# A change to a kernel

A Trainium2 kernel in raw Bass. Each change is traced through the code before it is run; then its result is given, and at the end why.

## The inputs

From the reference program:

~~~python
kernel_name = 'mk_gnn_preln_d2_gnn_r32_6c996a'
~~~

The reference program's inputs, by name, type and shape:

~~~text
x: float32 [50000, 160]
src: int32 [25000]
dst: int32 [25000]
edge_attr_16: float32 [25000, 16]
edge_attr_3: float32 [25000, 3]
edge_attr_4: float32 [25000, 4]
edge_attr_64: float32 [25000, 64]
node_vec1: float32 [50000, 1]
L0_gnn_gamma_s: float32 [64]
L0_gnn_beta_s: float32 [64]
L0_gnn_gamma_v: float32 [32]
L0_gnn_Ws_src: float32 [64, 64]
L0_gnn_Wv_src: float32 [32, 32]
L0_gnn_Ws_dst: float32 [64, 64]
L0_gnn_Wv_dst: float32 [32, 32]
L0_gnn_W_rbf: float32 [16, 224]
L0_gnn_W_alpha: float32 [96, 64]
L0_gnn_alpha_dot: float32 [1, 4, 16]
L0_gnn_Ws_val: float32 [96, 64]
L0_gnn_Wv_val: float32 [128, 32]
L0_gnn_Wg: float32 [64, 32]
L0_gnn_w2_ss: float32 [64]
L0_gnn_w2_sv: float32 [64]
L0_gnn_w2_vs: float32 [32]
L0_gnn_w2_vv0: float32 [32]
L0_gnn_w2_vv1: float32 [32]
L0_gnn_Ws_vlin: float32 [96, 64]
L0_gnn_Wv_vlin: float32 [128, 32]
L0_gnn_Wps: float32 [64, 64]
L0_gnn_Wpv: float32 [32, 32]
L1_gnn_ln1_w0: float32 [64]
L1_gnn_ln1_b0: float32 [64]
L1_gnn_ln1_w1: float32 [32]
L1_gnn_ln2_w0: float32 [64]
L1_gnn_ln2_b0: float32 [64]
L1_gnn_ln2_w1: float32 [32]
L1_gnn_msrc_ws: float32 [64, 64]
L1_gnn_msrc_wv: float32 [32, 32]
L1_gnn_mdst_ws: float32 [64, 64]
L1_gnn_mdst_bs: float32 [64]
L1_gnn_mdst_wv: float32 [32, 32]
L1_gnn_rw1: float32 [64, 64]
L1_gnn_rb1: float32 [64]
L1_gnn_rg1: float32 [64]
L1_gnn_rbe1: float32 [64]
L1_gnn_rw2: float32 [64, 64]
L1_gnn_rb2: float32 [64]
L1_gnn_rg2: float32 [64]
L1_gnn_rbe2: float32 [64]
L1_gnn_rw3: float32 [64, 224]
L1_gnn_roff: float32 [224]
L1_gnn_lin_ws: float32 [96, 128]
L1_gnn_lin_bs: float32 [128]
L1_gnn_lin_wv: float32 [128, 32]
L1_gnn_alpha_dot: float32 [8, 8]
L1_gnn_proj_ws: float32 [64, 64]
L1_gnn_proj_bs: float32 [64]
L1_gnn_proj_wv: float32 [32, 32]
L1_gnn_f1_ws: float32 [64, 192]
L1_gnn_f1_bs: float32 [192]
L1_gnn_f1_wv: float32 [32, 64]
L1_gnn_f2_ws: float32 [128, 64]
L1_gnn_f2_bs: float32 [64]
L1_gnn_f2_wv: float32 [64, 32]
~~~

## The kernel

This version passes the check below. Parts that the changes do not touch are left out, as marked.

~~~python
from contextlib import ExitStack
from itertools import zip_longest
import numpy as np
import concourse.bass as bass
from concourse import mybir
F32 = mybir.dt.float32
I32 = mybir.dt.int32
U32 = mybir.dt.uint32
ALU = mybir.AluOpType
ACT = mybir.ActivationFunctionType
AX_X = mybir.AxisListType.X
P = 128
C0, C1 = 64, 32
CV = 3 * C1
D = C0 + CV
WN = 2 * C0 + 3 * C1
EG = 4
NG = 8
FG = 4
RING = 2
# ... lines 21 to 36 left out
W_ALL = dict(ident=(P, P), low=(P, P))
# ... lines 38 to 46 left out
    def __init__(self, eng, sem, step=0, per_step=0, before=0):
        self.eng, self.sem, self.step, self.per_step, self.before = eng, sem, step, per_step, before
# ... lines 49 to 63 left out
def straight(pieces):
    for _ in pieces:
        pass
# ... lines 67 to 70 left out
def moments(nc, t, stats, n, mean, var, tmp):
# ... lines 72 to 78 left out
    if isinstance(n, int):
        yield
        t.wait(d)
        last = nc.vector.scalar_tensor_tensor(var, tmp[1], 1.0 / n, tmp[2], ALU.mult, ALU.add)
    else:
        yield from link(t, nc.vector.tensor_tensor(tmp[1], tmp[1], n, ALU.mult))
        last = nc.vector.tensor_tensor(var, tmp[1], tmp[2], ALU.add)
    yield from link(t, last)
MOMENTS = 6
def rsqrt(nc, t, y, v, tmp, ready):
    yield from link(t, nc.vector.tensor_scalar(y.bitcast(I32), v.bitcast(I32), -0.5, RSQRT_SEED, ALU.mult, ALU.add))
    for n in range(3):
        yield from link(t, nc.vector.tensor_tensor(tmp, y, y, ALU.mult))
        yield from link(t, nc.vector.scalar_tensor_tensor(tmp, tmp, -0.5, v, ALU.mult, ALU.mult))
        step = nc.vector.scalar_tensor_tensor(y, tmp, 1.5, y, ALU.add, ALU.mult)
# ... lines 94 to 97 left out
def prepare(nc, io, w, flags, T):
    with ExitStack() as ctx:
        sem = lambda n: ctx.enter_context(nc.semaphore(n))
        loaded, vec, pe_done = sem("prep_loaded"), sem("prep_vec"), sem("prep_pe")
        ps = ctx.enter_context(nc.psum_tensor("prep_ps", [P, 3, 512], F32))
# ... lines 103 to 107 left out
        with nc.Block() as block:
# ... lines 109 to 118 left out
            def _(pe):
                pe.wait_ge(loaded, N_IN)
                for n, l in enumerate((a, b)):
                    for k in range(3):
                        last = nc.tensor.matmul(ps[0:1, n, 0:D], l[f"beta{k}"], l[f"in{k}"], start=(k == 0), stop=(k == 2))
                last.then_inc(pe_done, 1)
# ... lines 125 to 128 left out
            def _(dve):
# ... lines 130 to 174 left out
                t.link(v.tensor_scalar(flags["last"][:], dstf[:], dstf[:, T - 1:T], None, ALU.is_equal))
                t.link(v.tensor_tensor(flags["mid"][:], flags["first"][:], flags["last"][:], ALU.max))
                t.link(v.tensor_scalar(flags["mid"][:], flags["mid"][:], -1.0, 1.0, ALU.mult, ALU.add))
                t.link(v.tensor_tensor(end[:], flags["first"][:], flags["last"][:], ALU.mult))
                t.link(v.tensor_tensor(flags["last"][:], flags["last"][:], end[:], ALU.subtract))
# ... lines 180 to 185 left out
def nodes(nc, io, w, N_STEPS):
    with ExitStack() as ctx:
# ... lines 188 to 213 left out
        with nc.Block() as block:
            @block.sync
            def _(sp):
                def load(step, b):
                    sp.dma_start(x[:, b], xs[step]).then_inc(x_in[b], 16)
                def store(step):
                    sp.wait_ge(out_ready, step + 1)
                    sp.dma_start(x1s[step], x1[:]).then_inc(x1_out, 16)
                    sp.wait_ge(gv_ready, step + 1)
                    sp.dma_start(gs[step], g[:]).then_inc(g_out, 16)
                    sp.dma_start(aggs[step], fill[:]).then_inc(fill_out, 16)
                load(0, 0)
                load(1, 1)
                sp.wait_ge(filled, NG)
                with sp.Fori(0, PAIRS - 1) as i:
                    for b in range(2):
                        store(2 * i + b)
                        load(2 * i + b + 2, b)
                store(2 * PAIRS - 2)
                if ODD:
                    load(2 * PAIRS, 0)
                store(2 * PAIRS - 1)
                if ODD:
                    store(2 * PAIRS)
# ... lines 238 to 240 left out
            def act_step(act, step, b):
                act.wait_ge(gv_ready, step)
                act.wait_ge(negm_ready, step + 1)
                for j in range(NG):
                    k = nc.scalar.activation(u[:, j], x[:, b, j], ACT.Relu, bias=negm[:, j:j + 1])
# ... lines 246 to 251 left out
            def dve_step(dve, step, b, half):
# ... lines 253 to 259 left out
                straight(moments(nc, t, stats[:], D, mean[:], var[:], tmps(NG)))
# ... lines 261 to 267 left out
                straight(moments(nc, t, stat2[:, 0], C0, mean2[:], var2[:], tmps(NG)))
                straight(moments(nc, t, stat2[:, 1], CV, mean3[:], var3[:], [tmp[:, i, NG:2 * NG] for i in range(4)]))
# ... lines 270 to 275 left out
                straight(rsqrt(nc, t, flat(r[:]), flat(e[:]), tmp[:, 0], r_ready))
                t.close()
                dve.wait_ge(r_ready, step + 1)
                dve.wait_ge(x1_out, 16 * step)
                for j in range(NG):
                    v.scalar_tensor_tensor(x1[:, j], u[:, j], r[:, 0, j:j + 1], x[:, b, j], ALU.mult, ALU.add)
                dve.wait_ge(g_out, 16 * step)
                for j in range(NG):
                    k = v.tensor_scalar(g[:, j, 0:C0], u[:, j, 0:C0], mean2[:, j:j + 1], r[:, 1, j:j + 1],
                                        ALU.subtract, ALU.mult)
                k.then_inc(out_ready, 1)
            @block.scalar
            def _(act):
                with act.Fori(0, PAIRS) as i:
                    for b in range(2):
                        act_step(act, 2 * i + b, b)
                if ODD:
                    act_step(act, N_STEPS - 1, 0)
            @block.vector
            def _(dve):
                for j in range(NG):
                    nc.vector.tensor_copy(fill[:, j], w["l1"]["fill"]).then_inc(filled, 1)
                with dve.Fori(0, PAIRS) as i:
                    for b in range(2):
                        dve_step(dve, 2 * i + b, b, i)
                if ODD:
                    dve_step(dve, N_STEPS - 1, 0, PAIRS)
class Radial:
    LN = EG + MOMENTS + 1 + RSQRT + 1
    def __init__(self, nc, io, w, ctx, T):
        self.nc, self.io, self.l, self.ident, self.groups = nc, io, w["l1"], w["ident"], T // EG
        sb = lambda n, s: ctx.enter_context(nc.sbuf_tensor("r_" + n, s, F32))
        pb = lambda n, s: ctx.enter_context(nc.psum_tensor("r_" + n, s, F32))
        sem = lambda n: ctx.enter_context(nc.semaphore("r_" + n))
        both = lambda f, n, *a: [f(f"{n}{i}", *a) for i in range(2)]
        self.rad_in = sb("rad_in", [65, EG * P])
# ... lines 312 to 318 stand in the diff
    def copies(self, sp):
        part = lambda m, g: m[:, bass.ds(g * (EG * P), EG * P)]
        def load(g):
            sp.dma_start(self.rad_in[0:64], part(self.io["attr64"], g)).then_inc(self.loaded, 16)
        def store(g):
            sp.wait_ge(self.ht_ready[1], g + 1)
            sp.dma_start(part(self.io["rad"], g), self.h[1][:]).then_inc(self.stored, 16)
        load(0)
        with sp.Fori(0, self.groups - 1) as i:
            sp.wait_ge(self.h_ready[0], i + 1)
            load(i + 1)
            store(i)
        store(self.groups - 1)
        sp.wait_ge(self.stored, 16 * self.groups)
    def hidden(self, pe, g, n):
        pe.wait_ge(self.z_ready[n], g)
        if n == 0:
            pe.wait_ge(self.loaded, 16 * g + 16)
        else:
            pe.wait_ge(self.ht_ready[0], g + 1)
        inp, wt = ((self.rad_in, self.l["r1"]), (self.h[0], self.l["r2"]))[n]
# ... lines 340 to 352 stand in the diff
        if n == 0:
# ... lines 354 to 360 stand in the diff
        self.nc.vector.memset(self.rad_in[64:65], 1.0).then_inc(self.ones_ready, 1)
    def layer_norm(self, dve, g, n):
        v, z, mean, var, factor, tmp = self.nc.vector, self.z[n], self.mean[n], self.var[n], self.factor[n], self.tmp[n]
        t = Tick(dve, self.vec[n], g, self.LN)
        wide = lambda a: a[:].unsqueeze(2).to_broadcast([P, EG, 64])
        dve.wait_ge(self.h_ready[n], g + 1)
        for j in range(EG):
            k = t.mark(v.bn_stats(self.stats[n][:, j], self.hz[n][:, j * 64:(j + 1) * 64]))
        yield
        t.wait(k)
        yield from moments(self.nc, t, self.stats[n][:], 64, mean[:], var[:], [tmp[:, i] for i in range(4)])
        c = t.mark(v.tensor_scalar(var[:], var[:], EPS, None, ALU.add))
        dve.wait_ge(self.zt_ready[n], g)
        t.mark(v.tensor_tensor(z[:], self.hz[n][:, 0:EG * 64].rearrange("p (j c) -> p j c", c=64), wide(mean), ALU.subtract))
        t.wait(c)
        yield from rsqrt(self.nc, t, factor[:], var[:], tmp[:, 0], self.r_ready[n])
        t.close()
        yield
        dve.wait_ge(self.r_ready[n], g + 1)
        v.tensor_tensor(z[:], z[:], wide(factor), ALU.mult).then_inc(self.z_ready[n], 1)
def edges(nc, io, w, flags, T, layer, vals, logits):
    H = (4, 8)[layer]
    SW, VW = C0 // H, C1 // H
    STEPS = T // EG
    KINDS = ("CBA", "BA")[layer]
    U = EG * len(KINDS)
    LAST_KIND = KINDS[0]
    K = 2 * EG
    l = w[("l0", "l1")[layer]]
    table = io[("g", "x1")[layer]]
    RADK = (16, 65)[layer]
    mrow = w[f"mrow{layer}"]
    with ExitStack() as ctx:
        name = lambda n: f"e{layer}_{n}"
        sb = lambda n, s, dt=F32: ctx.enter_context(nc.sbuf_tensor(name(n), s, dt))
        pb = lambda n, s: ctx.enter_context(nc.psum_tensor(name(n), s, F32))
# ... lines 397 to 408 left out
        tp = pb("tp", [P, RING, 512])
        mm = pb("mm", [P, RING, 512])
        o1 = pb("o1", [P, RING, 512])
        if layer == 0:
            normed = rows
            o2 = pb("o2", [P, RING, 512])
# ... lines 415 to 441 left out
        def kinds_at(g):
            return "".join(k for k in KINDS if 0 <= g - LAG[k] < STEPS)
        def units_before(g):
            return EG * sum(len(kinds_at(i)) for i in range(g))
        def groups(i, start):
# ... lines 447 to 450 left out
        LOOPED = range(DEPTH - 1, STEPS if layer == 0 else STEPS - 1)
        def run_steps(run, body):
            first = lambda g: kinds_at(g)[0] if kinds_at(g) else None
            for g in range(LOOPED.start):
                body(groups(g, 0), units_before(g), kinds_at(g), True, first(g + 1))
            with run.Fori(0, len(LOOPED)) as i:
                body(groups(i, LOOPED.start), i * U + units_before(LOOPED.start), KINDS, True, KINDS[0])
            for g in range(LOOPED.stop, STEPS + DEPTH - 1):
                body(groups(g, 0), units_before(g), kinds_at(g), False, first(g + 1))
        def units(kinds):
            return [(k, j) for j in range(EG) for k in kinds]
        with nc.Block() as block:
            @block.sync
            def _(sp):
                def load(g):
                    if layer == 0:
                        sp.dma_start(rad_in[:], io["attr16"][:, bass.ds(g * (EG * P), EG * P)]).then_inc(rad_ready, 16)
                    else:
                        sp.dma_start(rad_in[0:64], io["rad"][:, bass.ds(g * (EG * P), EG * P)]).then_inc(rad_ready, 16)
                if layer == 1:
                    sp.dma_start(edge_vec[:], io["attr3"]).then_inc(y_ready, 16)
                load(0)
                with sp.Fori(0, STEPS - 1) as g:
                    sp.wait_ge(mm_ready["A"], EG * g + EG + TWO)
                    load(g + 1)
            @block.gpsimd
            def _(pool):
# ... lines 478 to 481 left out
                with pool.Fori(0, STEPS) as g:
# ... lines 483 to 498 left out
            def _(pe):
# ... lines 500 to 503 left out
                def turn(g, j, kind, n, slot):
                    pe.wait_ge(tp_moved, n + 1)
                    if kind == "A":
                        if layer == 0:
                            pe.wait_ge(gathered[j], 32 * g + 32)
                        else:
                            pe.wait_ge(ns_ready, K * g + 2 * j + 2)
                            pe.wait_ge(nv_ready, K * g + 2 * j + 2)
                        src, cuts = normed[:, 2 * j:2 * j + 2].rearrange("p s c -> p (s c)"), (0, 128, 256, 320)
                    elif kind == "B":
                        pe.wait_ge(prod_ready, EG * g + j + 1 + TWO)
                        src, cuts = prod[:, j], (0, 128, 256, 352)
                    else:
                        pe.wait_ge(val_ready, EG * g + j + 1 + TWO)
                        src, cuts = val[:, j], (0, 128, 224)
                    for c in range(len(cuts) - 1):
                        m = cuts[c + 1] - cuts[c]
                        last = nc.tensor.transpose(tp[0:m, slot, c * P:(c + 1) * P], src[:, cuts[c]:cuts[c + 1]], w["ident"])
                    last.then_inc(tp_ready[kind], 1)
                def multiply(g, j, kind, n):
# ... lines 524 to 526 left out
                    if kind == "A":
# ... lines 528 to 535 left out
                        last = nc.tensor.matmul(o[:, D:D + WN], rad_in[:, j * P:(j + 1) * P], l["rad"], start=True, stop=True)
                    elif kind == "B":
# ... lines 538 to 544 left out
                        last = nc.tensor.matmul(o[:, B0 + CV:B0 + 2 * CV + 2 * C1], T2[0:CV], l["third"], start=False, stop=True,
                                                skip_group_check=True)
                    else:
# ... lines 548 to 550 left out
                        last = nc.tensor.matmul(o[:, 160:416], T1[0:CV], l["out1"], start=True, stop=True)
                    last.then_inc(mm_ready[kind], 1)
                def body(at, base, kinds, norm, ahead):
                    todo = units(kinds)
                    for i, (kind, j) in enumerate(todo):
                        if i + 1 < len(todo):
                            k, jj = todo[i + 1]
                            turn(at[k], jj, k, base + (i + 1), (i + 1) % RING)
                        elif ahead:
                            turn(next_group(at, ahead), 0, ahead, base + len(todo), 0)
                        multiply(at[kind], j, kind, base + i)
                turn(0, 0, "A", 0, 0)
                run_steps(pe, body)
            @block.scalar
            def _(act):
# ... lines 566 to 568 left out
                def move(g, j, kind, n, slot):
                    cols = (2 if kind == "C" else 3) * P
                    act.wait_ge(tp_ready[kind], EG * g + j + 1 + EG)
                    act.wait_ge(mm_ready[kind], EG * g + j + 1)
                    nc.scalar.copy(turned[:, KINDS.index(kind), j % RING, 0:cols], tp[:, slot, 0:cols]).then_inc(tp_moved, 1)
# ... lines 574 to 594 left out
                def relu(g):
                    act.wait_ge(negm_ready, g + 1)
                    act.wait_ge(ns_ready, K * g)
                    for k in range(K):
                        nc.scalar.activation(u[:, k], rows[:, k], ACT.Relu, bias=negm[:, k:k + 1]).then_inc(u_ready, 1)
# ... lines 600 to 605 left out
                def body(at, base, kinds, norm, ahead):
                    todo = units(kinds)
                    for i, (kind, j) in enumerate(todo):
                        if i + 1 < len(todo):
                            k, jj = todo[i + 1]
                            move(at[k], jj, k, base + (i + 1), (i + 1) % RING)
                        elif ahead:
                            move(next_group(at, ahead), 0, ahead, base + len(todo), 0)
# ... lines 614 to 623 left out
                move(0, 0, "A", 0, 0)
                run_steps(act, body)
            @block.vector
            def _(dve):
# ... lines 628 to 637 left out
                else:
# ... lines 639 to 650 left out
                    straight(rsqrt(nc, t, inverse, length, spare, r_ready))
# ... lines 652 to 686 left out
                def tile(t, at, j, kinds, more):
# ... lines 688 to 692 left out
                    both = [x for x in (c, b) if x]
# ... lines 694 to 707 left out
                    for x in both:
# ... lines 709 to 711 left out
                    for x in both:
                        x.plus()
                        more()
                    for x in both:
# ... lines 716 to 725 left out
                    for z in both:
# ... lines 727 to 807 left out
                def norm_at(g):
                    return layer == 1 and g < STEPS - 1
# ... lines 810 to 812 left out
                def body(at, base, kinds, norm, ahead):
# ... lines 814 to 818 left out
                    if not peeled or g > 0:
                        dve.wait_ge(prod_ready, EG * (min(g, STEPS) if peeled else g) + TWO)
# ... lines 821 to 823 left out
                    hi = min(3, STEPS - g + 2) if peeled else 3
# ... lines 825 to 827 left out
                    for j in range(EG):
# ... lines 829 to 832 left out
                        if norm and layer == 1 and (j == 0 or j == EG - 1):
                            straight(pieces)
# ... lines 835 to 847 left out
                if layer == 1:
                    t = Tick(dve, vec, 0, 0, before)
                    straight(row_moments(t, 0))
                    straight(row_factors(t, 0))
                    assert t.n == NORMS
                    row_scalars(0)
                run_steps(dve, body)
def softmax(nc, w, flags, T, layer, logits):
    H = (4, 8)[layer]
    DEN_EPS = (1e-16, 1e-12)[layer]
    with ExitStack() as ctx:
# ... lines 859 to 876 left out
        with nc.Block() as block:
            @block.tensor
            def _(pe):
                for n in range(3):
                    pe.wait_ge(wide_ready, n + 1)
                    src, out = (keys, keys_t) if n == 0 else (wide, turned)
                    for k in range(2 if n == 0 else 2 * H):
                        last = nc.tensor.transpose(out[:, k], src[:, k], w["ident"])
                    last.then_inc(turned_ready, 1)
# ... lines 886 to 891 left out
            def _(dve):
                v = nc.vector
                t = Tick(dve, vec)
                first, last, mid = flags["first"], flags["last"], flags["mid"]
# ... lines 896 to 908 left out
                if layer == 0:
                    t.mark(v.tensor_copy(flags["tt"][:], eq[:, 1, 1]))
                    t.link(v.tensor_tensor(work[:, 0], eq[:, 1, 1], w["low"], ALU.mult))
# ... lines 912 to 925 left out
                def combine():
                    bc = lambda f: f[:].unsqueeze(2).to_broadcast(ths)
                    t.link(v.tensor_tensor(total[:], total[:], bc(mid), ALU.mult))
                    for q, f in enumerate((first, last)):
# ... lines 930 to 946 left out
                t.link(v.tensor_tensor(fwd[:], fwd[:], ends[:].unsqueeze(2).to_broadcast(ths), ALU.mult))
                for h in range(H):
                    t.mark(v.tensor_tensor_scan(total[:, ::-1, h], flags["nxt"][:, ::-1], fwd[:, ::-1, h], 0.0, ALU.mult, ALU.add))
                t.done()
                t.mark(v.tensor_scalar(edge[:, 0], total[:, 0], open_[:], None, ALU.mult))
                t.link(v.tensor_copy(edge[:, 1], total[:, T - 1]))
                across(3, ALU.mult, eq, ALU.add)
                combine()
                t.link(v.tensor_scalar(total[:], total[:], DEN_EPS, None, ALU.add))
                t.link(v.reciprocal(total[:], total[:]))
                t.link(v.tensor_tensor(logits[:], logits[:], total[:], ALU.mult))
def scatter(nc, io, w, flags, T, layer, vals, alpha):
    H = (4, 8)[layer]
    STEPS = T // EG
    l = w[("l0", "l1")[layer]]
    table = io[("x1", "agg")[layer]]
    with ExitStack() as ctx:
        name = lambda n: f"a{layer}_{n}"
        sb = lambda n, s, dt=F32: ctx.enter_context(nc.sbuf_tensor(name(n), s, dt))
        pb = lambda n, s: ctx.enter_context(nc.psum_tensor(name(n), s, F32))
        sem = lambda n: ctx.enter_context(nc.semaphore(name(n)))
        weighted = sb("weighted", [P, EG, D])
        sums = sb("sums", [P, EG, D])
        merged = sb("merged", [P, D])
        same = sb("same", [P, EG])
        index = sb("index", [P, EG], I32)
        turned = sb("turned", [P, RING, 2 * P])
        rows = sb("rows", [P, EG, D])
        tp, out = pb("tp", [P, RING, 512]), pb("out", [P, RING, 512])
        vec, zeroed, sum_ready, tp_ready = sem("vec"), sem("zeroed"), sem("sum_ready"), sem("tp_ready")
        tp_moved, out_ready, row_ready = sem("tp_moved"), sem("out_ready"), sem("row_ready")
        index_ready, pool_gate = sem("index_ready"), sem("pool_gate")
        written = [sem(f"written{j}") for j in range(EG)]
# ... lines 980 to 985 stand in the diff
                def _(sp):
                    net.copies(sp)
            @block.gpsimd
            def _(pool):
                def hold(s, value):
                    pool.wait_ge(s, value)
                    pool.sem_inc(pool_gate, 1)
                bound = pool.to_reg(io["rows"] - 1)
                with pool.Fori(0, STEPS) as g:
                    for j in range(EG):
                        hold(written[j], 16 * g)
                        nc.gpsimd.tensor_copy(index[:, j:j + 1], flags["row"][:, bass.ds(g * EG + j, 1)]).then_inc(index_ready, 1)
                    for j in range(EG):
                        hold(index_ready, EG * g + j + 1)
                        hold(row_ready, EG * g + j + 1 + RING)
                        nc.gpsimd.indirect_dma_start(table, bass.IndirectOffsetOnAxis(ap=index[:, j:j + 1].bitcast(U32), axis=0),
                                                     rows[:, j], None, bounds_check=bound, oob_is_err=False,
                                                     compute_op=ALU.add).then_inc(written[j], 16)
                for j in range(EG):
                    pool.wait_ge(written[j], 16 * STEPS)
                pool.wait_ge(row_ready, tiles + 1 + RING)
                nc.gpsimd.indirect_dma_start(table, bass.IndirectOffsetOnAxis(ap=flags["tail_at"][:].bitcast(U32), axis=0),
                                             rows[:, 0], None, bounds_check=bound, oob_is_err=False,
                                             compute_op=ALU.add).then_inc(tails_written, 16)
                pool.wait_ge(tails_written, 16)
            @block.tensor
            def _(pe):
                pe.sem_inc(tp_ready, EG)
                def turn(i, j, src):
                    pe.wait_ge(tp_moved, i + 1)
                    for c, (a, b) in enumerate(((0, 128), (128, 160))):
                        last = nc.tensor.transpose(tp[0:b - a, j % RING, c * P:(c + 1) * P], src[:, a:b], w["ident"])
                    last.then_inc(tp_ready, 1)
                def turn_sums(g, j):
                    pe.wait_ge(sum_ready, EG * g + j + 1)
                    turn(EG * g + j, j, sums[:, j])
                def project(i, j):
                    pe.wait_ge(tp_moved, i + 1 + RING)
                    pe.wait_ge(row_ready, i + 1)
                    nc.tensor.matmul(out[:, j % RING, 0:D], turned[:, j % RING, 0:P], l["p0"], start=True, stop=False)
# ... lines 1026 to 1054 stand in the diff
                pe.wait_ge(merged_ready, 1)
                turn(tiles, 0, merged[:])
                project(tiles, 0)
            @block.scalar
            def _(act):
                act.sem_inc(tp_moved, RING)
                act.sem_inc(row_ready, RING)
                def move(i, j):
                    act.wait_ge(tp_ready, i + 1 + EG)
                    nc.scalar.copy(turned[:, j % RING], tp[:, j % RING, 0:2 * P]).then_inc(tp_moved, 1)
                def keep(i, j, uses):
                    act.wait_ge(out_ready, i + 1)
# ... lines 1067 to 1088 stand in the diff
            def _(dve):
                v = nc.vector
                for q in range(RING):
                    v.memset(tp[:, q], 0.0).then_inc(zeroed, 1)
                v.memset(sums[:], 0.0).then_inc(zeroed, 1)
                dve.wait_ge(zeroed, 3)
                def add_up(g, others):
                    t = Tick(dve, vec, g, 2)
                    dve.wait_ge(sum_ready, EG * g)
                    step = bass.ds(g * EG, EG)
                    t.mark(v.tensor_copy(same[:], flags["same"][:, step]))
                    t.mark(v.tensor_tensor(weighted[:].rearrange("p j (h c) -> p j h c", h=H),
                                           vals[:, step, :].rearrange("p j (h c) -> p j h c", h=H),
                                           alpha[:, step, :].unsqueeze(3).to_broadcast([P, EG, H, D // H]), ALU.mult))
                    t.done()
                    t.close()
                    for j in range(EG):
                        if j:
                            dve.wait_ge(sum_ready, EG * g + j)
                        dve.wait_ge(tp_ready, EG * g + j + 1)
                        v.scalar_tensor_tensor(sums[:, j], sums[:, (j - 1) % EG], same[:, j:j + 1], weighted[:, j],
                                               ALU.mult, ALU.add).then_inc(sum_ready, 1)
                        next(others, None)
                    straight(others)
# ... lines 1113 to 1124 stand in the diff
    N2 = 2 * FG
    c = w["ff"]
    FN = FG * P
    with ExitStack() as ctx:
        sb = lambda n, s, dt=F32: ctx.enter_context(nc.sbuf_tensor("f_" + n, s, dt))
        pb = lambda n, s: ctx.enter_context(nc.psum_tensor("f_" + n, s, F32))
        sem = lambda n: ctx.enter_context(nc.semaphore("f_" + n))
        x, agg, a0 = sb("x", [P, 2, N2, D]), sb("agg", [P, 2, N2, D]), sb("a0", [P, 2, N2])
        u, y = sb("u", [P, N2, D]), sb("y", [P, 2, N2, D])
        norm = sb("norm", [P, 2, N2, 161])
        res, a0_kept = sb("res", [P, 2, N2, D]), sb("a0_kept", [P, 2, N2])
        stats, stat2 = sb("stats", [P, N2, 6]), sb("stat2", [P, 2, N2, 6])
        mean, negm, var = sb("mean", [P, N2]), sb("negm", [P, N2]), sb("var", [P, N2])
        share = sb("share", [P, 2 * N2])
        mean2, var2 = sb("mean2", [P, 2, N2]), sb("var2", [P, 2, N2])
        r, r2, tmp = sb("r", [P, N2]), sb("r2", [P, 2, N2]), sb("tmp", [P, 4, 2 * N2])
        sT, vT = sb("sT", [65, 2, FN]), sb("vT", [CV, 2, FN])
        hid, gate = sb("hid", [P, 2, FN]), sb("gate", [P, 2, FN])
        f0, f1 = sb("f0", [P, 2, FN]), sb("f1", [65, 2, FN])
        o = sb("o", [P, 2, FG, D])
        pS, pV = pb("pS", [65, FN]), pb("pV", [CV, FN])
        pH, pG, p0, p1 = pb("pH", [P, FN]), pb("pG", [P, FN]), pb("p0", [P, FN]), pb("p1", [64, FN])
        pO = pb("pO", [P, 2, 512])
        x_in, o_out = [sem("x_in0"), sem("x_in1")], [sem("o_out0"), sem("o_out1")]
        vec, negm_ready, u_ready, r_ready, y_ready = sem("vec"), sem("negm_ready"), sem("u_ready"), sem("r_ready"), sem("y_ready")
        scale_ready, ns_ready, nv_ready, res_ready = sem("scale_ready"), sem("ns_ready"), sem("nv_ready"), sem("res_ready")
        s_turned, v_turned, s_moved, v_moved = sem("s_turned"), sem("v_turned"), sem("s_moved"), sem("v_moved")
        g_mm, hid_mm, fv_mm, hid_ready, gate_ready = sem("g_mm"), sem("hid_mm"), sem("fv_mm"), sem("hid_ready"), sem("gate_ready")
        f_ready, o_mm, o_ready, gate_pe, pool_gate = sem("f_ready"), sem("o_mm"), sem("o_ready"), sem("gate_pe"), sem("pool_gate")
        grp = lambda a: a.rearrange("(g p j) c -> g p j c", p=P, j=N2)
        xs, aggs, outs = grp(io["x1"]), grp(io["agg"]), grp(io["out"])
        a0s = io["a0"].rearrange("(g p j) c -> g p (j c)", p=P, j=N2)
        FRONT = N2 + MOMENTS + 1 + RSQRT + 2 * N2 + (MOMENTS + 1) + 3 + RSQRT + 1
        HALVES = 2 * STEPS
        def known(n, low, high=STEPS):
            return isinstance(n, int) and low <= n < high
        assert STEPS % 2 and STEPS > 4
        def steps(run, step, peeled=0):
            step(0, 0, True, False, False)
            step(1, 1, True, True, False)
            pairs = (STEPS - 3) // 2
            if pairs > peeled:
                with run.Fori(0, pairs - peeled) as i:
                    step(2 * i + 2, 0, True, True, True)
                    step(2 * i + 3, 1, True, True, True)
            for s in range(2 * (pairs - peeled) + 2, STEPS - 1):
                step(s, s % 2, True, True, True)
            step(STEPS - 1, 0, False, True, True)
        with nc.Block() as block:
            @block.sync
            def _(sp):
                def load(s, b):
                    sp.dma_start(x[:, b], xs[s]).then_inc(x_in[b], 16)
                    sp.dma_start(agg[:, b], aggs[s]).then_inc(x_in[b], 16)
                    sp.dma_start(a0[:, b], a0s[s]).then_inc(x_in[b], 16)
                def store(k, step, h, slot):
                    sp.wait_ge(o_ready, FG * (k + 1))
                    sp.dma_start(outs[step][:, h * FG:(h + 1) * FG], o[:, slot]).then_inc(o_out[slot], 16)
                def step(s, b, front, back, more):
                    if not known(s, STEPS - 2):
                        sp.wait_ge(res_ready, s + 1)
                        load(s + 2, b)
                    if more:
                        store(2 * s - 3, s - 2, 1, 1)
                    if back:
                        store(2 * s - 2, s - 1, 0, 0)
                load(0, 0)
                load(1, 1)
                steps(sp, step, 1)
                store(HALVES - 3, STEPS - 2, 1, 1)
                store(HALVES - 2, STEPS - 1, 0, 0)
                store(HALVES - 1, STEPS - 1, 1, 1)
                for slot in range(2):
                    sp.wait_ge(o_out[slot], 16 * STEPS)
# ... lines 1199 to 1203 left out
                def step(s, b, front, back, more):
                    hold(ns_ready, N2 * (s + 1))
                    if back:
                        hold(o_ready, FG * (2 * s - 2))
                    nc.gpsimd.tensor_copy(a0_kept[:, b], a0[:, b])
                    nc.gpsimd.tensor_tensor(res[:, b], x[:, b], y[:, b], ALU.add).then_inc(res_ready, 1)
                steps(pool, step)
            @block.vector
            def _(dve):
# ... lines 1213 to 1272 left out
                def step(s, b, front, back, more):
                    t = Tick(dve, vec, s + 1, FRONT)
                    n, o = s + 1, 1 - b
                    earlier = outputs(2 * s - 3, s - 2, b, 1, s - 2) if more else iter(())
                    later = outputs(2 * s - 2, s - 1, o, 0, s - 1) if back else iter(())
                    if front:
                        among(first_moments(t, n, o, (s + 1) // 2 if known(s, 0) else nth[b]), earlier)
                    straight(earlier)
                    if front:
                        if back:
                            dve.wait_ge(res_ready, s)
                        sums(n, o)
                    if back:
                        gated(2 * s - 1, 1)
                    if front:
                        sum_moments(t, n, o)
                        among(factors(t, n, o), later)
                    straight(later)
                    gated(2 * s, 0)
                    if front:
                        scalars(n, o)
# ... lines 1294 to 1300 left out
                straight(first_moments(t, 0, 0, 0))
                sums(0, 0)
                sum_moments(t, 0, 0)
                straight(factors(t, 0, 0))
# ... lines 1305 to 1308 left out
                with dve.Fori(0, (STEPS - 3) // 2) as i:
# ... lines 1310 to 1312 left out
                step(STEPS - 1, 0, False, True, True)
                straight(outputs(HALVES - 3, STEPS - 2, 1, 1, STEPS - 2))
                gated(HALVES - 1, 1)
                for h in range(2):
                    straight(outputs(HALVES - 2 + h, STEPS - 1, 0, h, STEPS - 1))
            @block.tensor
            def _(pe):
                def turn(k, step, b, h):
                    for part, ready, moved, rows, a, done in ((pS, ns_ready, s_moved, 65, 0, s_turned),
                                                              (pV, nv_ready, v_moved, CV, 65, v_turned)):
                        pe.wait_ge(ready, N2 * step + (h + 1) * FG)
                        pe.sem_inc(gate_pe, 1)
                        pe.wait_ge(moved, k)
                        pe.sem_inc(gate_pe, 1)
                        for j in range(FG):
                            last = nc.tensor.transpose(part[:, j * P:(j + 1) * P], norm[:, b, h * FG + j, a:a + rows], w["ident"])
                        last.then_inc(done, 1)
                def hidden(k, slot):
                    pe.wait_ge(s_moved, k + 1)
                    pe.wait_ge(gate_ready, k)
                    nc.tensor.matmul(pG[:], c["s"][:, 128:256], sT[:, slot], start=True, stop=True).then_inc(g_mm, 1)
                    pe.wait_ge(hid_ready, k)
                    nc.tensor.matmul(pH[:], c["s"][:, 0:128], sT[:, slot], start=True, stop=True).then_inc(hid_mm, 1)
                    pe.wait_ge(v_moved, k + 1)
                    pe.wait_ge(f_ready, k)
                    nc.tensor.matmul(p0[:], c["v0"], vT[:, slot], start=True, stop=True)
                    nc.tensor.matmul(p1[:], c["v1"], vT[:, slot], start=True, stop=True).then_inc(fv_mm, 1)
# ... lines 1340 to 1350 left out
                def step(s, b, front, back, more):
                    if back:
                        hidden(2 * s - 1, 1)
                    turn(2 * s, s, b, 0)
                    if back:
                        output(2 * s - 2, 0)
                    turn(2 * s + 1, s, b, 1)
                    hidden(2 * s, 0)
                    if back:
                        output(2 * s - 1, 1)
                steps(pe, step)
                hidden(HALVES - 1, 1)
# ... lines 1363 to 1365 left out
            def _(act):
                def move(k, slot):
                    act.wait_ge(s_turned, k + 1)
                    nc.scalar.copy(sT[:, slot], pS[:]).then_inc(s_moved, 1)
                    act.wait_ge(v_turned, k + 1)
                    if not known(k, 0, 2):
                        act.wait_ge(fv_mm, k - 1)
                    nc.scalar.copy(vT[:, slot], pV[:]).then_inc(v_moved, 1)
# ... lines 1374 to 1379 left out
                def hidden_of(k, slot):
                    act.wait_ge(hid_mm, k + 1)
                    nc.scalar.activation(hid[:, slot], pH[:], ACT.Silu).then_inc(hid_ready, 1)
                def relu(n, b):
                    act.wait_ge(negm_ready, n + 1)
                    act.wait_ge(y_ready, N2 * n)
                    for j in range(N2):
                        nc.scalar.activation(u[:, j], x[:, b, j], ACT.Relu, bias=negm[:, j:j + 1]).then_inc(u_ready, 1)
# ... lines 1388 to 1394 left out
                def step(s, b, front, back, more):
                    if back:
                        gate_of(2 * s - 1, 1)
                    if front:
                        relu(s + 1, 1 - b)
                    if back:
                        hidden_of(2 * s - 1, 1)
                    move(2 * s, 0)
                    move(2 * s + 1, 1)
                    gate_of(2 * s, 0)
                    hidden_of(2 * s, 0)
                    if front:
                        vectors(s + 1, 1 - b)
# ... lines 1408 to 1412 left out
def build(nc, io, N_ROWS, T):
    with ExitStack() as ctx:
# ... lines 1415 to 1420 left out
        w["ident"], w["low"] = w["all"]["ident"], w["all"]["low"]
        w["mrow0"], w["mrow1"] = sb("message_bias0", [1, D])[:], sb("message_bias1", [1, D])[:]
        flags = {n: sb(n, [P, T + EG], I32) for n in ("src", "dst", "row")}
        flags |= {n: sb(n, [P, T]) for n in ("same", "nxt", "first", "last", "mid")}
# ... lines 1425 to 1483 left out
def kernel(**inputs):
    import concourse.bacc as bacc
    from concourse.bass_utils import run_bass_kernel_spmd as run
# ... lines 1487 to 1490 left out
    T = -(-E // (P * EG)) * EG
# ... lines 1492 to 1546 left out
    w_all = place(W_ALL, {"ident": [(0, 0, np.eye(P, dtype=f32))], "low": [(0, 0, np.tril(np.ones((P, P), f32), -1))]})
# ... lines 1548 to 1559 left out
    io["rad"] = nc.dram_tensor("table_rad", (64, E_ROWS), F32).ap()
    io["out"] = nc.dram_tensor("out", (N_ROWS, D), F32, kind="ExternalOutput").ap()
    build(nc, io, N_ROWS, T)
    got = run(nc, [{f"in_{k}": m for k, m in arrays.items()}], core_ids=[0]).results[0]["out"]
    return got[:N]
~~~

## The check

Each version is built for the chip and then run in the instruction-level simulator with its race detector on. The run must end, and the outputs must be finite and agree with the reference within bounds. A version can fail by a data race, a semaphore race, a deadlock, NaN or inf, wrong values, a read of memory that it has not written, or a refusal by the build. The simulator fills memory that was never written with NaN and refuses most reads of bytes that still belong to an earlier tile.

## Change 1, to the kernel above

~~~diff
--- before.py
+++ after.py
@@ -312,7 +312,7 @@
         self.h = [sb("h1", [65, EG * P]), sb("h2", [64, EG * P])]
         self.z, self.stats, self.tmp = both(sb, "z", [P, EG, 64]), both(sb, "stats", [P, EG, 6]), both(sb, "tmp", [P, 4, EG])
         self.mean, self.var, self.factor = (both(sb, n, [P, EG]) for n in ("mean", "var", "factor"))
-        self.hz, self.zt = both(pb, "hz", [P, 512]), pb("zt", [64, EG * P])
+        self.hz, self.zt = both(pb, "hz", [P, 512]), both(pb, "zt", [64, EG * P])
         self.loaded, self.stored, self.ones_ready, self.gate_pe = (sem(n) for n in ("loaded", "stored", "ones_ready", "gate_pe"))
         self.vec, self.h_ready, self.r_ready, self.z_ready, self.zt_ready, self.ht_ready = (
             both(sem, n) for n in ("vec", "h_ready", "r_ready", "z_ready", "zt_ready", "ht_ready"))
@@ -340,13 +340,13 @@
         for j in range(EG):
             last = self.nc.tensor.matmul(self.hz[n][:, j * 64:(j + 1) * 64], inp[:, j * P:(j + 1) * P], wt, start=True, stop=True)
         last.then_inc(self.h_ready[n], 1)
-    def turn(self, pe, g, n, used):
+    def turn(self, pe, g, n):
         pe.wait_ge(self.z_ready[n], g + 1)
         pe.sem_inc(self.gate_pe, 1)
-        pe.wait_ge(self.ht_ready[1 - n], used)
+        pe.wait_ge(self.ht_ready[n], g)
         pe.sem_inc(self.gate_pe, 1)
         for j in range(EG):
-            last = self.nc.tensor.transpose(self.zt[:, j * P:(j + 1) * P], self.z[n][:, j], self.ident)
+            last = self.nc.tensor.transpose(self.zt[n][:, j * P:(j + 1) * P], self.z[n][:, j], self.ident)
         last.then_inc(self.zt_ready[n], 1)
     def gates(self, act, g, n):
         act.wait_ge(self.zt_ready[n], g + 1)
@@ -354,7 +354,7 @@
             act.wait_ge(self.h_ready[1], g)
         else:
             act.wait_ge(self.stored, 16 * g)
-        self.nc.scalar.activation(self.h[n][0:64], self.zt[:], ACT.Silu, bias=self.l[f"rbe{n + 1}"],
+        self.nc.scalar.activation(self.h[n][0:64], self.zt[n][:], ACT.Silu, bias=self.l[f"rbe{n + 1}"],
                                   scale=self.l[f"rg{n + 1}"]).then_inc(self.ht_ready[n], 1)
     def ones(self):
         self.nc.vector.memset(self.h[0][64:65], 1.0)
@@ -980,6 +980,12 @@
         tails_ready, merged_ready, tails_written = sem("tails_ready"), sem("merged_ready"), sem("tails_written")
         tiles = EG * STEPS
         net = Radial(nc, io, w, ctx, T) if layer == 0 else None
+        def run_steps(run, step):
+            step(0, 0, True)
+            step(1, 1, True)
+            with run.Fori(2, STEPS - 1) as g:
+                step(g, 2, True)
+            step(STEPS - 1, 2, False)
         with nc.Block() as block:
             if net:
                 @block.sync
@@ -1026,29 +1032,29 @@
                     nc.tensor.matmul(out[:, j % RING, 0:D], turned[0:32, j % RING, P:2 * P], l["p1"],
                                      start=False, stop=True).then_inc(out_ready, 1)
                 pe.wait_ge(zeroed, 3)
+                def step(g, low, high):
+                    if net:
+                        net.turn(pe, g, 0)
+                        if low > 1:
+                            net.turn(pe, g - 2, 1)
+                        if high:
+                            net.hidden(pe, g + 1, 0)
+                        if low > 0:
+                            net.hidden(pe, g - 1, 1)
+                    for j in range(EG):
+                        if j < EG - 1 or high:
+                            turn_sums(g + (j + 1) // EG, (j + 1) % EG)
+                        if j < EG - 1 or high:
+                            project(EG * g + j, j)
                 if net:
                     pe.wait_ge(net.ones_ready, 1)
                     net.hidden(pe, 0, 0)
-                    net.turn(pe, 0, 0, 0)
                 turn_sums(0, 0)
-                with pe.Fori(0, STEPS - 1) as g:
-                    if net:
-                        net.hidden(pe, g + 1, 0)
-                        net.hidden(pe, g, 1)
-                    for j in range(EG):
-                        turn_sums(g + (j + 1) // EG, (j + 1) % EG)
-                        project(EG * g + j, j)
-                        if net and j == 2:
-                            net.turn(pe, g + 1, 0, g)
-                    if net:
-                        net.turn(pe, g, 1, g + 2)
+                run_steps(pe, step)
                 if net:
+                    net.turn(pe, STEPS - 2, 1)
                     net.hidden(pe, STEPS - 1, 1)
-                    pe.wait_ge(net.ht_ready[1], STEPS - 1)
-                    net.turn(pe, STEPS - 1, 1, STEPS)
-                for j in range(EG - 1):
-                    turn_sums(STEPS - 1, j + 1)
-                    project(tiles - EG + j, j)
+                    net.turn(pe, STEPS - 1, 1)
                 project(tiles - 1, EG - 1)
                 pe.wait_ge(row_ready, tiles - 1 + RING)
                 nc.tensor.matmul(out[:, 0, 256:256 + D], flags["tt"][:], sums[:, EG - 1], start=True, stop=True).then_inc(tails_ready, 1)
@@ -1067,22 +1073,20 @@
                     act.wait_ge(written[j], 16 * uses)
                     nc.scalar.copy(rows[:, j], out[:, j % RING, 0:D]).then_inc(row_ready, 1)
                 act.wait_ge(zeroed, 3)
+                def step(g, low, high):
+                    if net:
+                        net.gates(act, g, 0)
+                        if low > 1:
+                            net.gates(act, g - 2, 1)
+                    for j in range(EG):
+                        if j < EG - 1 or high:
+                            move(EG * g + j + 1, j + 1)
+                        keep(EG * g + j, j, g)
+                move(0, 0)
+                run_steps(act, step)
                 if net:
-                    net.gates(act, 0, 0)
-                move(0, 0)
-                with act.Fori(0, STEPS - 1) as g:
-                    for j in range(EG):
-                        move(EG * g + j + 1, j + 1)
-                        keep(EG * g + j, j, g)
-                    if net:
-                        net.gates(act, g + 1, 0)
-                        net.gates(act, g, 1)
-                if net:
+                    net.gates(act, STEPS - 2, 1)
                     net.gates(act, STEPS - 1, 1)
-                for j in range(EG):
-                    if j < EG - 1:
-                        move(tiles - EG + j + 1, j + 1)
-                    keep(tiles - EG + j, j, STEPS - 1)
                 move(tiles, 0)
                 keep(tiles, 0, STEPS)
             @block.vector
@@ -1113,12 +1117,19 @@
                 def together(*pieces):
                     for _ in zip_longest(*pieces):
                         yield
+                def step(g, low, high):
+                    norms = []
+                    if net and high:
+                        norms.append(net.layer_norm(dve, g + 1, 0))
+                    if net and low > 0:
+                        norms.append(net.layer_norm(dve, g - 1, 1))
+                    add_up(g, together(*norms))
                 if net:
                     net.ones()
                     straight(net.layer_norm(dve, 0, 0))
-                with dve.Fori(0, STEPS - 1) as g:
-                    add_up(g, together(net.layer_norm(dve, g + 1, 0), net.layer_norm(dve, g, 1)) if net else iter(()))
-                add_up(STEPS - 1, net.layer_norm(dve, STEPS - 1, 1) if net else iter(()))
+                run_steps(dve, step)
+                if net:
+                    straight(net.layer_norm(dve, STEPS - 1, 1))
                 dve.wait_ge(tails_ready, 1)
                 v.tensor_copy(merged[:], out[:, 0, 256:256 + D]).then_inc(merged_ready, 1)
 def feed(nc, io, w, STEPS):
~~~

### Trace

1. The hunks in order.
- `self.zt` goes from one PSUM tensor [64, EG*P] to a pair; one more bank.
- `turn` loses `used`, waits on `ht_ready[n]` >= g instead of `ht_ready[1 - n]`, and writes `zt[n]`.
- `gates` reads `zt[n]`.
- `run_steps` is added in `scatter`: steps 0 and 1 peeled, a loop from 2 to STEPS-2, then the last step peeled.
- PE: the loop becomes `step`, with `turn(g,0)`, `turn(g-2,1)`, `hidden(g+1,0)`, `hidden(g-1,1)` ahead of the sums work; the tail is rewritten.
- ACT: `gates(g,0)` and `gates(g-2,1)` lead each step; the tail is rewritten.
- DVE: each step pairs `layer_norm(g+1,0)` with `layer_norm(g-1,1)`; the tail is rewritten.
- `copies` (SP), `hidden`'s printed waits and `layer_norm` are untouched.

2. PSUM space. Layer 0 `scatter` holds `tp` [P, 2, 512], which is 4096 bytes per partition, and `out`, another 4096. `hz` is two tensors of 512 fp32, 4096 together. `zt` is now two tensors of 4*128 = 512 fp32, 4096 together. The sum is 16384 bytes, exactly the 8 banks of 2 KiB. Does an outer tensor hold a bank? `feed` alone takes six [.,512] tensors plus `pO` of two banks, also eight, and `prepare` closes its own stack. The space fits on the printed lines.

3. Operand legality. The transposes write [64, 128] slices inside one bank, and ACT reads `zt[n][:]` as [64, 512] from PSUM into SBUF `h[n][0:64]`. Shapes and memories are those of the former single tensor. `zt[n]` is written by `turn` before `zt_ready[n]` rises, and `gates` waits on that semaphore. This closes.

4. Reuse of `zt[n]`. `turn(g,n)` overwrites what `gates(g-1,n)` read. `pe.wait_ge(self.ht_ready[n], g)` requires g activations of that half, so trip g-1's read is complete. With each half on its own bank, waiting on the other half is no longer needed for this buffer. This closes.

5. PE start, layer 0. `hidden(0,0)` waits `loaded` >= 16, which comes from SP's `load(0)`, and raises `h_ready[0]` to 1. `turn_sums(0,0)` waits `sum_ready` >= 1; DVE's first sum of `add_up(0)` is issued before its first `next(others, None)`, so it arrives. PE's wait `tp_moved` >= 1 is met by ACT's initial increment of 2.

6. PE `step(0,0,True)`. `turn(0,0)` waits `z_ready[0]` >= 1, given by DVE's `straight(net.layer_norm(dve, 0, 0))`. `hidden(1,0)` waits `z_ready[0]` >= 1 and `loaded` >= 32. SP at i = 0 passes `sp.wait_ge(self.h_ready[0], 1)` and issues `load(1)`, so 32 arrives. `h_ready[0]` becomes 2. `low > 0` is false, so no second-half product is issued.

7. The rest of step 0. DVE's `layer_norm(1,0)` gets `h_ready[0]` >= 2 and later raises `z_ready[0]` to 2. ACT runs `move(0,0)` after PE's first sums transpose, then `gates(0,0)` needs `zt_ready[0]` >= 1 and `h_ready[1]` >= 0; `ht_ready[0]` becomes 1. The last `turn_sums(1,0)` of the step needs `sum_ready` >= 5, the first sum of DVE's `add_up(1)`, which precedes that step's first `next`. It needs `sum_ready` >= 4 and `tp_ready` >= 5, both reachable. PE finishes step 0.

8. SP after `load(1)`. At i = 0 it next runs `store(0)`: `sp.wait_ge(self.ht_ready[1], g + 1)`, that is `ht_ready[1]` >= 1. Only after this can SP go to i = 1, wait `h_ready[0]` >= 2 and issue `load(2)`. The question is whether the deeper second-half pipeline still lets `ht_ready[1]` rise in time.

9. PE `step(1,1,True)` in issue order. `turn(1,0)` waits `z_ready[0]` >= 2 and `ht_ready[0]` >= 1: both come by step 7. `low > 1` is false with low = 1, so no `turn(.,1)`. `high` is true: `hidden(2,0)` runs `pe.wait_ge(self.z_ready[n], g)`, which is 2 and is met, then `pe.wait_ge(self.loaded, 16 * g + 16)`, which is 48. `load(0)` and `load(1)` give only 32; the missing 16 come from `load(2)`.

10. Chain from `load(2)`. It sits behind SP's wait for `ht_ready[1]` >= 1. That semaphore is raised only by `gates(act, ., 1)`, first called as `net.gates(act, g - 2, 1)` with g = 2. That call waits `zt_ready[1]` >= 1, raised by `turn(pe, 0, 1)`, first called as `net.turn(pe, g - 2, 1)` in PE's step 2. PE cannot reach step 2 before it passes `hidden(2,0)` in step 1. It cannot even reach `hidden(0,1)`, which stands after `hidden(2,0)` in the same step. The ring is closed: PE waits on SP, SP waits on ACT, ACT waits on PE.

11. Can another increment break the ring? `loaded` is raised only by SP's `load`, and `ht_ready[1]` only by the activation in `gates` with n = 1; neither semaphore gets a starting increment on the printed lines. Waits on a queue stop the later instructions of that queue: the Trainium skill's architecture overview gives each engine its own instruction stream and program counter, synchronising only through semaphores. Nothing else can issue `load(2)`.

12. Why the earlier order lived. There, trip 0 issued `hidden(1,0)`, `hidden(0,1)` and, at its end, `turn(0,1)`; `hidden(2,0)` belonged to trip 1. So `ht_ready[1]` could reach 1 before PE asked for 48. The change delays the second half's transpose by two steps while `copies` still puts `store(i)` before `load(i + 2)`.

13. State at the stop. DVE in `add_up(1)` takes its first `next` and `layer_norm(2,0)` waits `h_ready[0]` >= 3, which only `hidden(2,0)` gives. ACT runs out of transposes and sums to move. Pool waits on rows. Every engine with work left is waiting.

14. Does a race come first? `hidden(1,0)` overwrites `hz[0]` only after `z_ready[0]` >= 1, raised after DVE's reads of it. `rad_in` is reloaded by `load(1)` only after `h_ready[0]` >= 1. `hz`, `zt`, `tp` and `out` are in separate banks. `tp` is transposed into only after `zeroed` >= 3. No unordered pair turns up in steps 0 and 1.

15. Other places. For layer 1 `net` is None and `together()` with no pieces yields nothing, so those steps keep their old sums order. PE's last step skips `project` for j = 3, and the tail issues `project(tiles - 1, EG - 1)`. ACT's last step does `keep` for all four j and three moves. These counts match, but layer 0 never gets there.

16. Forecast: a hang in layer 0's `scatter`, at PE's `hidden(2,0)` waiting `loaded` >= 48, while SP holds `load(2)` behind `ht_ready[1]` >= 1. It follows from program order on three queues and holds on every schedule. The buffer split itself is sound.

Verdict before the run: it deadlocks (chance of passing: 3 in 100).

### Result

The version deadlocked.

~~~text
DeadlockException: Deadlock detected!
simulate(): machine quiescent with 31 timeline(s) still parked — deadlock:
  core 0 I-2640: parked on SemWait { wait: SyncWait { sync_type: semaphore, id: 153, ant_name: Some("a0_row_ready"), wait_mode: sem_ge_reg, wait_value: None, wait_reg: Some("Pool_tmp_2631") }, receive_overhead_ns: 8 }
  core 0 I-2743: parked on SemWait { wait: SyncWait { sync_type: semaphore, id: 163, ant_name: Some("r_loaded"), wait_mode: sem_ge_imm, wait_value: Some(48), wait_reg: None }, receive_overhead_ns: 29 }
  core 0 I-2994: parked on SemWait { wait: SyncWait { sync_type: semaphore, id: 170, ant_name: Some("r_h_ready1"), wait_mode: sem_ge_imm, wait_value: Some(1), wait_reg: None }, receive_overhead_ns: 8 }
  core 0 I-3223: parked on SemWait { wait: SyncWait { sync_type: semaphore, id: 169, ant_name: Some("r_h_ready0"), wait_mode: sem_ge_imm, wait_value: Some(3), wait_reg: None }, receive_overhead_ns: 7 }
[cut]
~~~

## Trying a fix

Step 10 names it: `r_loaded` stops at 32 of 48, while `r_h_ready0` waits for 3. Stores must trail loads by three trips. Step 15 missed a tail ring: `turn(STEPS - 1, 1)` precedes `project(tiles - 1, EG - 1)`, yet needs `gates(STEPS - 2, 1)` behind `keep(tiles - 1)`.

~~~diff
--- before.py
+++ after.py
@@ -325,9 +325,13 @@
             sp.dma_start(part(self.io["rad"], g), self.h[1][:]).then_inc(self.stored, 16)
         load(0)
-        with sp.Fori(0, self.groups - 1) as i:
+        for i in range(2):
             sp.wait_ge(self.h_ready[0], i + 1)
             load(i + 1)
-            store(i)
-        store(self.groups - 1)
+        with sp.Fori(2, self.groups - 1) as i:
+            sp.wait_ge(self.h_ready[0], i + 1)
+            load(i + 1)
+            store(i - 2)
+        for i in range(3):
+            store(self.groups - 3 + i)
         sp.wait_ge(self.stored, 16 * self.groups)
     def hidden(self, pe, g, n):
@@ -1052,9 +1056,9 @@
                 turn_sums(0, 0)
                 run_steps(pe, step)
+                project(tiles - 1, EG - 1)
                 if net:
                     net.turn(pe, STEPS - 2, 1)
                     net.hidden(pe, STEPS - 1, 1)
                     net.turn(pe, STEPS - 1, 1)
-                project(tiles - 1, EG - 1)
                 pe.wait_ge(row_ready, tiles - 1 + RING)
                 nc.tensor.matmul(out[:, 0, 256:256 + D], flags["tt"][:], sums[:, EG - 1], start=True, stop=True).then_inc(tails_ready, 1)
~~~

`load(i + 1)` now precedes `store(i - 2)`, so `hidden(i + 1, 0)` and `hidden(i - 1, 1)` can run before `gates(i, 0)` and `gates(i - 2, 1)`. The three trailing stores keep the total at `16 * self.groups`. In the tail, `project(tiles - 1, EG - 1)` frees the last `keep` before the remaining transposes. No wait is removed and no memory is added. The remaining risk is a left-out line or another hidden fault; a pass is likely. Chance of passing: 88 in 100.

The patched version passed the check.

The run confirms that the two hunks together pass the check; the patched version was not run on a chip. It tested neither hunk alone, so the tail ring is argued from the code. The patch cures both faults and keeps the deeper pipeline. `project(tiles - 1, EG - 1)` now also leads `turn(STEPS - 2, 1)` and `hidden(STEPS - 1, 1)`, earlier than the ring requires; only `turn(STEPS - 1, 1)` has to follow it.

## Why change 1 failed

The deciding rule is that a wait stops every later instruction of its queue. It comes from the code's queue orders, together with the Trainium skill's overview: each engine has its own stream, and they meet only through semaphores. A chip would hang as well (not run).

Before the change, PE's order issued `turn(g, 1)` within trip g, ahead of the next trip's first-half load wait, so a store directly after each load was safe.

The same rule decides the tail: two queues must not each hold, behind a wait, the instruction that the other's wait needs. Formerly ACT issued `gates(STEPS - 1, 1)` before its last step's `keep` calls, and PE issued the matching `turn` before the projections of that step.

The trace in hindsight. The forecast was right about the hang. Steps 8 to 10 decided it, and the first run settles that ring's PE end.

Step 13 is false in "ACT runs out of transposes and sums to move": ACT stops earlier, in `gates(1,0)` at `act.wait_ge(self.h_ready[1], g)` with g = 1.

Step 15 matched counts but missed the order in the drained tail.

To carry over. When a software pipeline is deepened, recheck every queue that the change leaves alone: ahead of each wait it must already have issued whatever that wait's producer needs from it. Here these are the loads ahead of each store's wait. Check order as well as counts in the drained tail.
